# A change to a kernel

A Trainium2 kernel in raw Bass. Each change is traced through the code before it is run; then its result is given, and at the end why.

## The inputs

From the reference program:

~~~python
kernel_name = 'mk_recurrent_d1_jaxref_r8_7c90e2'
_drawn_inputs = setup_inputs
def setup_inputs(seed: int=0):
    np.random.seed(seed)
    _w = jnp.asarray
    def _L0_attn_setup():
        import jax, jax.numpy as jnp
        import numpy as np
        D_MODEL = 256
        NUM_HEADS = 16
        HEAD_DIM = D_MODEL // NUM_HEADS
        SCALE = HEAD_DIM ** (-0.5)
        ALPHA = 1.0
        key = jax.random.key(seed)
        ks = jax.random.split(key, 9)
        B, T = (2, 256)
        s = 0.02
        w = lambda k: jax.random.normal(k, (D_MODEL, D_MODEL), jnp.float32) * s
        b = lambda k: jax.random.normal(k, (D_MODEL,), jnp.float32) * s
        return {'x': jax.random.normal(ks[0], (B, T, D_MODEL), jnp.float32), 'q_w': w(ks[1]), 'q_b': b(ks[2]), 'k_w': w(ks[3]), 'k_b': b(ks[4]), 'v_w': w(ks[5]), 'v_b': b(ks[6]), 'o_w': w(ks[7]), 'o_b': b(ks[8])}
    _L0_attn_in = _L0_attn_setup()
    def _L0_ffn_setup():
        import jax, jax.numpy as jnp
        import numpy as np
        NUM_EXPERTS = 8
        HIDDEN = 256
        INTER = 256
        TOP_K = 2
        key = jax.random.key(seed)
        ks = jax.random.split(key, 7)
        hidden_states = jax.random.normal(ks[0], (4, 256, HIDDEN), dtype=jnp.float32)
        gate_w = jax.random.normal(ks[1], (HIDDEN, NUM_EXPERTS), dtype=jnp.float32) * 0.02
        fc1_w = jax.random.normal(ks[2], (NUM_EXPERTS, HIDDEN, INTER), dtype=jnp.float32) * 0.02
        fc1_b = jnp.zeros((NUM_EXPERTS, INTER), dtype=jnp.float32)
        fc2_w = jax.random.normal(ks[3], (NUM_EXPERTS, INTER, HIDDEN), dtype=jnp.float32) * 0.02
        fc2_b = jnp.zeros((NUM_EXPERTS, HIDDEN), dtype=jnp.float32)
        alpha = jax.random.normal(ks[4], (NUM_EXPERTS,), dtype=jnp.float32)
        return {'hidden_states': hidden_states, 'gate_w': gate_w, 'fc1_w': fc1_w, 'fc1_b': fc1_b, 'fc2_w': fc2_w, 'fc2_b': fc2_b, 'alpha': alpha}
    _L0_ffn_in = _L0_ffn_setup()
    _d = {'L0_attn_x': _L0_attn_in['x'], 'L0_attn_q_w': _L0_attn_in['q_w'], 'L0_attn_q_b': _L0_attn_in['q_b'], 'L0_attn_k_w': _L0_attn_in['k_w'], 'L0_attn_k_b': _L0_attn_in['k_b'], 'L0_attn_v_w': _L0_attn_in['v_w'], 'L0_attn_v_b': _L0_attn_in['v_b'], 'L0_attn_o_w': _L0_attn_in['o_w'], 'L0_attn_o_b': _L0_attn_in['o_b'], 'L0_ffn_gate_w': _L0_ffn_in['gate_w'], 'L0_ffn_fc1_w': _L0_ffn_in['fc1_w'], 'L0_ffn_fc1_b': _L0_ffn_in['fc1_b'], 'L0_ffn_fc2_w': _L0_ffn_in['fc2_w'], 'L0_ffn_fc2_b': _L0_ffn_in['fc2_b'], 'L0_ffn_alpha': _L0_ffn_in['alpha']}
    _x0 = _d['L0_attn_x']
    _d['L0_attn_x'] = jax.random.normal(jax.random.fold_in(jax.random.key(seed), 1), (4, 1024, 256), dtype=_x0.dtype)
    del _x0
    return _d
def setup_inputs(seed=0):
    import zlib
    import numpy as np
    out = dict(_drawn_inputs(seed))
    spreads = {'L0_ffn_fc1_b': (0.0, 0.8), 'L0_ffn_fc2_b': (0.0, 0.8)}
    factors = {'L0_attn_q_w': 8.0,
     'L0_attn_q_b': 8.0,
     'L0_attn_k_w': 8.0,
     'L0_attn_k_b': 8.0,
     'L0_attn_v_w': 8.0,
     'L0_attn_v_b': 8.0,
     'L0_attn_o_w': 8.0,
     'L0_attn_o_b': 8.0,
     'L0_ffn_gate_w': 8.0,
     'L0_ffn_fc1_w': 8.0,
     'L0_ffn_fc2_w': 8.0,
     'L0_ffn_alpha': 8.0}
    for name, (base, spread) in spreads.items():
        noise = np.random.default_rng([zlib.crc32(name.encode()), seed]).standard_normal(out[name].shape)
        drawn = base * np.exp(spread * noise) if base else spread * noise
        out[name] = jnp.asarray(drawn.astype(out[name].dtype))
    for name, factor in factors.items():
        out[name] = (out[name] * factor).astype(out[name].dtype)
    return out
~~~

## The kernel

This version passes the check below. Parts that the changes do not touch are left out, as marked.

~~~python
import concourse.bass as bass
from concourse import mybir
from contextlib import ExitStack
fp32 = mybir.dt.float32
bf16 = mybir.dt.bfloat16
i32 = mybir.dt.int32
ALU = mybir.AluOpType
ACT = mybir.ActivationFunctionType
# ... lines 9 to 14 stand in the diff
TB = T // P
NT = B * TB
HQ = 4
NQ = B * H // HQ
QF = HQ * HD
SCALE = HD ** -0.5
EPS = 1e-5
NEG = -3.0e38
BANK = 512
K_PART = (0, 0, 1, 1, 0, 2)
Q_PART = (0, 1, 0, 1, 2, 0)
NSPLIT = 3
DATA_ROWS = len(K_PART) * HD
DECAY_ROWS = (TB - 1) + 2
SCORE_ROWS = DATA_ROWS + DECAY_ROWS
# ... lines 30 to 32 left out
    width = P * (ib + 1)
    if width > BANK:
        PIECES += [(ib, 0, h, 1, BANK) for h in range(HQ)]
        width -= BANK
    PIECES += [(ib, P * (ib + 1) - width, h, BANK // width, width) for h in range(0, HQ, BANK // width)]
NP = len(PIECES)
TYPES = [[[(0, h, 0)] for h in range(HQ)]]
for jb in range(1, TB // 2):
    TYPES.append([[(jb, h, 0), (TB - jb, h, T - P * jb)] for h in range(HQ)])
TYPES.append([[(TB // 2, h, 0), (TB // 2, h + 1, T // 2)] for h in range(0, HQ, 2)])
NTY = len(TYPES)
UNITS = [(k, n, parts) for k, units in enumerate(TYPES) for n, parts in enumerate(units)]
NU = 2 * len(UNITS)
LAST_OF_TYPE = [2 * sum(len(u) for u in TYPES[:k + 1]) for k in range(NTY)]
SLOT = {(k, u): HQ * (k % 2) + ((u + 2) % HQ if k == 0 else u) for k, u, _ in UNITS}
# ... lines 48 to 54 stand in the diff
assert len(BATCH_STEP) == NTY
SHARES_STEP = 27
COUNTS_AT = 20
ROUTE_FROM = 3
EVACUATE = 5
AHEAD = 14
AHEAD_OF_MAXIMA = 4
PACE = 3
STORE_AT = 6
INVERT_ITEM = 4
def stream(ahead, more=2):
    items = [("piece", ahead, i) for i in range(AHEAD if ahead else 0, NP)]
    items += [("piece", ahead + 1, i) for i in range(AHEAD_OF_MAXIMA)] + [("maxima", ahead, 0)]
    items += [("piece", ahead + 1, i) for i in range(AHEAD_OF_MAXIMA, AHEAD)]
    return [item for item in items if item[1] <= more]
PRO = len(stream(0))
SKIP = 16
WIN = len(stream(1))
assert WIN % PIECE_BANKS == 0 and NU % SCORE_BANKS == 0 and WIN == NU + len(EXTRA_ITEM)
# ... lines 74 to 78 left out
PADS_WITH = FIRST_TAIL - 1
NORMALISE_FROM = (NU * (NQ - 2), NU * (NQ - 1))
SLOTS = (2 * B * T + E * (P - 1)) // P
CH = 4
INVERT_BESIDE = 5
TURN_BIAS = 1
STEP = 2 * CH
STRAIGHT = 3 * STEP
LOOP_END = (SLOTS - 1) // STEP
MOVES = [NT * r // (FIRST_TAIL - MOVE_FROM) for r in range(FIRST_TAIL - MOVE_FROM + 1)]
assert max(b - a for a, b in zip(MOVES, MOVES[1:])) <= CH
PIECE = 2 * P
A_PIECES = KT * T // PIECE
NORMALISE_BESIDE = range(24, 24 + A_PIECES)
CT = BANK // P
# ... lines 94 to 100 stand in the diff
DEEP = 4
PAIRS = TB // 2
assert DEEP == PAIRS
AHEAD_OF_PRODUCT = 2
def rnd_of(n, j):
    return n // CH if isinstance(n, int) else LOOP_ROUND[0] * (STEP // CH) + j // CH
LOOP_ROUND = [None]
def skewed(eng, stages):
    def straight(tiles):
        for n in tiles:
            for what, ahead in stages:
                if 0 <= n + ahead < SLOTS:
                    what(n + ahead, n + ahead)
    straight(range(-CH, STRAIGHT))
# ... lines 115 to 119 left out
    straight(range(LOOP_END * STEP, SLOTS))
# ... lines 121 to 125 left out
def items_at(i, n):
    steps = 8 * CHUNKS * (B - PLAIN)
    at = 8 * i + n
    count = lambda k: max(0, -(-(k - SKIP) * PRO // (steps - SKIP)))
    return count(at + 1) - count(at)
# ... lines 131 to 137 left out
        if m + AHEAD_OF_PRODUCT < NT // 2:
            ahead(m + AHEAD_OF_PRODUCT)
def attention_moe_kernel(nc, x, wqT, wkT, wvT, woT, qb, kb, vb, ob, gate, w1, b1, w2, b2, alpha,
                         ident_f, ident_b, mask_neg, mask_negT, before, k_rows, q_rows, numbers, empty_rows, out):
    x_t = x.rearrange("b (t p) d -> p (b t) d", p=P)
    out_t = out.rearrange("b (t p) d -> p (b t) d", p=P)
    ctx = ExitStack()
    with ctx:
        def sb(name, shape, dt=fp32):
            return ctx.enter_context(nc.sbuf_tensor(name, shape, dt))
        def sem(name):
            return ctx.enter_context(nc.semaphore(name))
        k_parts = nc.dram_tensor("k_parts", [NSPLIT, NQ * QF, T], bf16).ap()
        q_parts = nc.dram_tensor("q_parts", [NSPLIT, NQ * QF, T], bf16).ap()
        xn_dram = nc.dram_tensor("xn_dram", [B * T, D], fp32).ap()
# ... lines 153 to 161 stand in the diff
        y_t = y_dram[0:2 * B * T, :].rearrange("(t p k) d -> p t (k d)", p=P, k=2)
        wq_sb = sb("wq_sb", [P, KT, D])
        wk_sb = sb("wk_sb", [P, KT, D])
        wvg_sb = sb("wvg_sb", [P, KT, D + E])
        wo_sb = sb("wo_sb", [P, KT, D])
        qb_sb = sb("qb_sb", [P, KT])
        kb_sb = sb("kb_sb", [P, KT])
        kbs_sb = sb("kbs_sb", [P, KT])
        vb_sb = sb("vb_sb", [P, D])
        ob_sb = sb("ob_sb", [P, D])
        w1_sb = sb("w1_sb", [P, E * KT, D])
        w2_sb = sb("w2_sb", [P, E * KT, D])
        alpha_sb = sb("alpha_sb", [P, E])
        num_sb = sb("num_sb", [P, numbers.shape[1]])
        idf = sb("idf", [P, P])
        idb = sb("idb", [P, P], bf16)
        mask_sb = sb("mask_sb", [P, P], bf16)
        maskT_sb = sb("maskT_sb", [P, P], bf16)
        before_sb = sb("before_sb", [P, 2 * P], bf16)
        v_all = sb("v_all", [P, NQ, TB, QF])
        logits = sb("logits", [P, NT, E])
        weight = sb("weight", [P, NT, 2])
        slot = sb("slot", [P, NT, 2], i32)
# ... lines 185 to 193 stand in the diff
            words = cols if dt == fp32 else cols // 2
            a = arena[:, at[0]:at[0] + words]
            at[0] += words
            assert at[0] <= ARENA
            return a if dt == fp32 else a.bitcast(dt)
        def cut_parts():
            return [cut(NSPLIT * BANK, bf16).rearrange("p (s t) -> p s t", s=NSPLIT) for _ in range(4)]
        parts = [cut_parts()]
        xnT = [cut(KT * BANK).rearrange("p (k t) -> p k t", k=KT) for _ in range(CHUNKS)]
        last_parts = at[0]
        parts += [cut_parts()]
        after_probs = at[0]
        xb = [cut(CT * D).rearrange("p (t d) -> p t d", d=D) for _ in range(CHUNKS)]
        xnb = [cut(CT * D).rearrange("p (t d) -> p t d", d=D) for _ in range(CHUNKS)]
        whole = [[cut(BANK) for _ in range(4)] for _ in range(CHUNKS)]
        at[0] = ARENA - 2 * E * D
        gat = [cut(NT * E).rearrange("p (t e) -> p t e", e=E) for _ in range(6)]
        counts = cut(2 * NT * E).rearrange("p (h t e) -> p h t e", h=2, e=E)
        ahead_in, of_tile = counts[:, 0, :, :], counts[:, 1, :, :]
        col = [cut(NT) for _ in range(8)]
        need = cut(E * NT).rearrange("p (e k) -> p e k", e=E)
        ahead = cut(E * E).rearrange("p (e f) -> p e f", e=E)
        full = cut(SLOTS * (E - 1)).rearrange("p (n e) -> p n e", e=E - 1)
        some = [cut(E) for _ in range(3)]
        pad_f, past = [cut(E) for _ in range(2)]
        expert_f = cut(SLOTS)
        picked_b = cut(NT * E, bf16).rearrange("p (t e) -> p t e", e=E)
        tiles, base, upto = some
        upto_tile = gat[5]
        slot_f = cut(NT * 2).rearrange("p (t k) -> p t k", k=2)
        at[0] = 0
        probs = [cut(T) for _ in range(NSLOT)]
        assert at[0] == after_probs and HQ * T <= last_parts
        oT = cut(T)
        ob_rows = oT[:, 0:D].bitcast(bf16).rearrange("p (h d) -> p h d", h=2)
        ob_rest = oT[:, D:2 * D]
# ... lines 230 to 242 stand in the diff
        ysb = [cut(D) for _ in range(STEP)]
        assert at[0] <= NSLOT * T
        at[0] = after_moe = DEEP * 4 * D
        ya = [cut(4 * D).rearrange("p (t k d) -> p t k d", t=2, k=2) for _ in range(DEEP)]
        assert at[0] <= NSLOT * T
        at[0] = 0
        gsum = [cut(2 * D) for _ in range(DEEP)]
        so = [cut(2 * D) for _ in range(DEEP)]
        assert at[0] <= after_moe
        aug = sb("aug", [P, 2 * AUG, HQ, T], bf16)
        k_aug = [aug[:, n, :, :] for n in range(AUG)]
        q_aug = [aug[:, AUG + n, :, :] for n in range(AUG)]
        x_all = aug[:, :, :, :].rearrange("p a h t -> p (a h t)").bitcast(fp32)[:, 0:NT * D]
        x_all = x_all.rearrange("p (t d) -> p t d", d=D)
# ... lines 257 to 274 left out
        def score_bank(q, i):
            return bank(i % 6) if is_last(q) else bank(PIECE_BANKS + i % SCORE_BANKS)
        ident_in = sem("ident_in"); weights_in = sem("weights_in"); consts_in = sem("consts_in")
        bias_ready = sem("bias_ready"); wk_scaled = sem("wk_scaled")
        x_in = [sem(f"x_in{c}") for c in range(CHUNKS)]; rstd_ready = sem("rstd_ready")
        var_ready = sem("var_ready"); std_ready = sem("std_ready"); xn_ready = sem("xn_ready")
        xn_out = [sem(f"xn_out{c}") for c in range(CHUNKS)]
        xpose_done = sem("xpose_done"); xT_ready = sem("xT_ready")
        proj_done = sem("proj_done"); first_done = sem("first_done"); proj_out = sem("proj_out"); split_done = sem("split_done")
        parts_out = [sem(f"parts_out{c}") for c in range(CHUNKS)]
        v_done = sem("v_done"); v_out = sem("v_out")
        ln_step = sem("ln_step"); split_step = sem("split_step"); gate_step = sem("gate_step")
        m_step = sem("m_step")
        passed = sem("passed")
# ... lines 289 to 295 stand in the diff
        ones_set = sem("ones_set"); vq_ready = sem("vq_ready")
        aug_in = [sem(f"aug_in{n}") for n in range(AUG)]
        piece_done = sem("piece_done"); piece_used = sem("piece_used")
        m_split = sem("m_split"); mT_ready = sem("mT_ready"); m_in = sem("m_in")
        s_done = sem("s_done"); exp_done = sem("exp_done")
        pv_done = sem("pv_done"); o_out = sem("o_out")
        o_stored = sem("o_stored"); sums_in = sem("sums_in"); inverse_ready = sem("inverse_ready")
        inverse_out = sem("inverse_out"); inverse_in = sem("inverse_in"); a_normed = sem("a_normed")
        xg_in = [sem(f"xg_in{n}") for n in range(CH)]
        t1_done = sem("t1_done"); xgT_out = sem("xgT_out"); l1_done = sem("l1_done"); h_out = sem("h_out")
        g_done = sem("g_done"); w1_ready = sem("w1_ready"); l2_done = sem("l2_done")
        y_out = sem("y_out"); y_stored = [sem(f"y_stored{n}") for n in range(STEP)]
        x_all_in = sem("x_all_in"); a_in = [sem(f"a_in{b}") for b in range(B)]
        ya_in = [sem(f"ya_in{n}") for n in range(DEEP)]
        vb_turned = sem("vb_turned"); vb_out = sem("vb_out"); vb_done = sem("vb_done"); ob_step = sem("ob_step"); ob_split = sem("ob_split"); s_proj = sem("s_proj"); y_scaled = sem("y_scaled")
        gsum_done = sem("gsum_done"); silu_done = sem("silu_done"); sg_done = sem("sg_done")
        fin_done = sem("fin_done"); stored = sem("stored")
        SIDES = [(side, m) for side in range(2) for m in range(KT)]
        e_index = num_sb[:, 0:E]
        at_num = E
        multiples = num_sb[:, at_num:at_num + NT]
        at_num += NT
        is_ahead = num_sb[:, at_num:at_num + E * E].rearrange("p (e f) -> p e f", e=E)
        at_num += E * E
        tile_index = num_sb[:, at_num:at_num + SLOTS]
        at_num += SLOTS
        y_row_f = num_sb[:, at_num:at_num + 2 * NT]
        at_num += 2 * NT
        assert at_num == numbers.shape[1]
        def spread(ap, n):
            return bass.AP(ap.tensor, ap.offset, [list(x) for x in ap.ap] + [[0, n]])
        def over(ap, n):
            return bass.AP(ap.tensor, ap.offset, [list(ap.ap[0]), [0, n]] + [list(x) for x in ap.ap[1:]])
        def many_zeros(n):
            return bass.AP(zeros[:, :].tensor, zeros[:, :].offset,
                           [list(zeros[:, :].ap[0]), [0, n], [1, D]])
        best, first, second, gap, gexp, where, norm, low = col
        block = ctx.enter_context(nc.Block())
        @block.sync
        def _(sp):
            for c in range(CHUNKS):
                sp.sem_inc(parts_out[c], 16 * 4)
                sp.sem_inc(xn_out[c], 16)
            sp.sem_inc(o_stored, 16 * 2 * HQ)
            def load_x_chunk(b, c):
                sp.dma_start(xb[c], x_t[:, bass.ds(TB * b + CT * c, CT), :]).then_inc(x_in[c], 16)
            weights = lambda w: w.rearrange("(k p) n -> p k n", p=P)
            load_x_chunk(0, 0)
            sp.dma_start(idf[:, :], ident_f).then_inc(ident_in, 16)
            loads = {"wk": (wk_sb[:, :, :], weights(wkT)), "wq": (wq_sb[:, :, :], weights(wqT)),
                     "qb": (qb_sb[:, :], qb), "kb": (kb_sb[:, :], kb), "vb": (vb_sb[:, :], vb),
                     "wv": (wvg_sb[:, :, 0:D], weights(wvT)), "gate": (wvg_sb[:, :, D:D + E], weights(gate)),
                     "idb": (idb[:, :], ident_b), "mask": (mask_sb[:, :], mask_neg),
                     "maskT": (maskT_sb[:, :], mask_negT), "before": (before_sb[:, :], before),
                     "num": (num_sb[:, :], numbers), "alpha": (alpha_sb[:, :], alpha),
                     "wo": (wo_sb[:, :, :], weights(woT)), "ob": (ob_sb[:, :], ob)}
            for name in WEIGHTS:
                sp.dma_start(*loads[name]).then_inc(weights_in, 16)
            load_x_chunk(0, 1)
            for name in CONSTS:
                sp.dma_start(*loads[name]).then_inc(consts_in, 16)
# ... lines 357 to 363 stand in the diff
            def chunk(b, c, more):
                i = CHUNKS * b + c
                if more == 0:
                    load_maxima(0, 0)
                for n, (side, m) in enumerate(SIDES):
                    sp.wait_ge(split_done, 4 * i + n + 9)
                    dst = (k_parts, q_parts)[side]
                    sp.dma_start(dst[:, bass.ds(b * D + m * P, P), c * BANK:(c + 1) * BANK].rearrange("s p t -> p s t"),
                                 parts[c][n]).then_inc(parts_out[c], 16)
                    if b == PLAIN and c == 0 and n < 2:
                        if n == 0:
                            for half in range(CHUNKS):
                                sp.wait_ge(parts_out[half], 16 * 4 * (PLAIN + 1))
                        for g in range(6 * n, 6 * n + 6):
# ... lines 378 to 387 left out
            def load_rows(q, n, g):
                rows = slice(HD * (g // 2), HD * (g // 2 + 1))
                aug, src, part = ((k_aug, k_parts, K_PART), (q_aug, q_parts, Q_PART))[g % 2]
                sp.dma_start(aug[n][rows, :, :],
                             src[part[g // 2], bass.ts(q, QF), :].rearrange("(h d) t -> d h t", d=HD)
# ... lines 393 to 399 left out
            def store_quad(q):
                sp.wait_ge(o_out, q + 2)
                for h in range(HQ):
                    row = 2 * HD * h
                    sp.dma_start(a_dram[bass.ds(QF * q + HD * h, HD), :], oT[row:row + HD, :]).then_inc(o_stored, 16)
                    sp.dma_start(sum_dram[bass.ds(HQ * q + h, 1), :].rearrange("o (s w) -> o s w", s=HD),
# ... lines 406 to 415 left out
            def load_inverses(n, b):
# ... lines 417 to 420 left out
                for g in range(per):
                    row = inv_dram[KT * per * b + g:KT * per * b + g + 1, :]
                    sp.dma_start(inverse[HD * g:HD * (g + 1), :, :],
                                 bass.AP(row.tensor, row.offset, [[0, HD], [per * T, KT], [1, T]])
# ... lines 425 to 432 left out
            def window(q, n, also=lambda: None):
                for g in range(2 * len(K_PART)):
                    if g == STORE_AT and q > 0:
                        store_quad(q - 1)
                    if q + 2 < NQ:
                        sp.wait_ge(s_done, NU * q + 1 + PACE * g // 2)
# ... lines 439 to 444 left out
            for q in range(1, FIRST_TAIL):
# ... lines 446 to 452 left out
                else:
                    sp.wait_ge(routed, 1)
                    sp.wait_ge(pads_ready, 1)
                    for dst, src in ((b1_sb, b1), (b2_sb, b2)):
                        sp.dma_start(dst[:, per * t:per * (t + 1), :],
                                     src[:, per * t:per * (t + 1), :]).then_inc(moe_w_in, 16)
            def prepare_normalising():
                store_inverses(0, 0, B - 1)
                sp.wait_ge(vq_ready, HQ * (B - 1) + 1)
                load_a(0)
                load_inverses(0, 0)
            load_sums(0, B - 1)
            window(NQ - 3, (NQ - 3) % AUG, prepare_normalising)
            load_a(1)
            load_inverses(0, 1)
# ... lines 468 to 478 stand in the diff
            def load_x_pair(m):
                sp.dma_start(x_all[:, bass.ts(m, 2), :], x_t[:, bass.ts(m, 2), :]).then_inc(x_all_in, 16)
            rounds = SLOTS // CH
            straight = rounds - (NT // 2 - CH - 1)
            for n in range(CH, CH * straight):
                load_tile(n, n % CH)
                if n == 6:
                    store_quad(NQ - 1)
                elif n == 9:
                    load_sums(B - 1, B)
                elif n == 10:
                    load_a(B - 1)
                elif n == 14:
                    store_inverses(1, B - 1, B)
                elif n == 16:
                    load_inverses(1, B - 1)
                elif n >= CH * (straight - 1):
                    if n == CH * (straight - 1):
                        sp.wait_ge(s_done, NU * NQ + 1)
                    load_x_pair(n % CH)
            with sp.Fori(straight, rounds) as t:
                for j in range(CH):
                    load_tile(CH * t + j, j)
                load_x_pair(t + CH - straight)
            load_x_pair(NT // 2 - 1)
            for n in range(CH * rounds, SLOTS):
                load_tile(n, n % CH)
            def load_y(m, j):
                sp.dma_start(ya[j].rearrange("p t k d -> p t (k d)"), y_t[:, 2 * m:2 * m + 2, :]).then_inc(ya_in[j], 16)
            for j in range(STEP):
                sp.wait_ge(y_stored[j], 16 * len(range(j, SLOTS, STEP)))
            for j in range(PAIRS):
                load_y(j, j)
            sp.wait_ge(x_all_in, 16 * NT // 2)
            for m in range(NT // 2):
                if m + DEEP < NT // 2:
                    sp.wait_ge(gsum_done, m + 1)
                    load_y(m + DEEP, m % DEEP)
                sp.wait_ge(fin_done, m + 1)
                sp.dma_start(out_t[:, 2 * m:2 * m + 2, :], x_all[:, 2 * m:2 * m + 2, :]).then_inc(stored, 16)
            sp.wait_ge(stored, 16 * NT // 2)
# ... lines 520 to 526 stand in the diff
                i = CHUNKS * b + c
                for n in range(4):
# ... lines 529 to 538 stand in the diff
            def take_v(q, n):
                nc.gpsimd.tensor_copy(v_q[n][:, :, :, 0:HD],
                                      v_all[:, q, :, :].rearrange("p t (h d) -> p t h d", d=HD)
                                      ).then_inc(vq_ready, 1)
            def next_v(q, n):
                pool.wait_ge(pv_done, NTY * q + 3)
                take_v(q + 1, (n + 1) % AUG)
            pool.wait_ge(v_out, NT)
            take_v(0, 0)
            step = [0]
            def after(ins):
                step[0] += 1
                ins.then_inc(route_step, 1)
                pool.wait_ge(route_step, step[0])
            def total(dst, src):
                n = src.shape[-1]
                while n > 2:
                    half = (n + 1) // 2
                    after(nc.gpsimd.tensor_tensor(src[:, :, 0:n - half], src[:, :, 0:n - half], src[:, :, half:n],
                                                  ALU.add))
                    n = half
                after(nc.gpsimd.tensor_tensor(dst, src[:, :, 0], src[:, :, 1], ALU.add))
# ... lines 561 to 563 left out
            while by < NT:
                nc.gpsimd.tensor_copy(dst[:, 0:by, :], src[:, 0:by, :])
                after(nc.gpsimd.tensor_tensor(dst[:, by:, :], src[:, by:, :], src[:, 0:NT - by, :], ALU.add))
                src, dst, by = dst, src, 2 * by
            assert src is upto_tile
            pool.sem_inc(summed, 1)
            next_v(0, 0)
            pool.wait_ge(shares_ready, 1)
            for k, share in ((0, first), (1, low)):
                after(nc.gpsimd.tensor_tensor(gat[0], gat[1 + 2 * k], over(alpha_sb[:, :], NT), ALU.mult))
                total(where, gat[0])
                after(nc.gpsimd.tensor_tensor(weight[:, :, k], where, share, ALU.mult))
            after(nc.gpsimd.tensor_tensor(dst, src, of_tile, ALU.subtract))
            after(nc.gpsimd.tensor_tensor(dst, dst, ahead_in, ALU.add))
            pool.wait_ge(bases_ready, 1)
            after(nc.gpsimd.tensor_tensor(dst, dst, over(base, NT), ALU.add))
            for k in range(2):
                after(nc.gpsimd.tensor_tensor(gat[0], gat[1 + 2 * k], dst, ALU.mult))
                total(slot_f[:, :, k], gat[0])
            after(nc.gpsimd.tensor_copy(slot[:, :, :], slot_f))
# ... lines 584 to 592 stand in the diff
                        out_offset=bass.IndirectOffsetOnAxis(ap=pad_slot[:, e:e + 1], axis=0)).then_inc(xs_zero, 16)
            def normalise(b, n):
                if b < len(NORMALISE_FROM):
                    pool.wait_ge(exp_done, NORMALISE_FROM[b] + 2 * n + SCORE_BANKS + 1)
                if n == 0:
                    pool.wait_ge(inverse_in, 16 * P // HD * (b + 1))
                    pool.wait_ge(a_in[b], 16)
                k, cols = n * PIECE // T, slice(n * PIECE % T, n * PIECE % T + PIECE)
                ins = nc.gpsimd.tensor_tensor(a_all[:, b, k, cols], a_all[:, b, k, cols], inverse[:, k, cols], ALU.mult)
                if n == A_PIECES - 1:
# ... lines 603 to 633 stand in the diff
                    next_v(q, q % AUG)
                for n in range(A_PIECES):
                    normalise(b, n)
            pool.wait_ge(table_in, 16)
            for n in range(SLOTS):
                if n in NORMALISE_BESIDE:
                    normalise(B - 1, n - NORMALISE_BESIDE[0])
                pool.wait_ge(y_out, n + 3)
                nc.gpsimd.indirect_dma_start(
                    out=y_dram, in_=ysb[n % STEP], in_offset=None,
                    out_offset=bass.IndirectOffsetOnAxis(ap=y_row_of[:, n:n + 1], axis=0)).then_inc(y_stored[n % STEP], 16)
        @block.scalar
        def _(act):
            act.sem_inc(proj_out, 2)
            act.sem_inc(exp_done, SCORE_BANKS)
# ... lines 649 to 668 left out
            def take_values(i, b, c, t):
                act.wait_ge(v_done, 4 * i + t + 1)
                nc.scalar.activation(v_all[:, bass.ts(b, HQ), CT * c + t, :],
# ... lines 672 to 710 left out
            def window(q, first=False):
                for i in range(NU):
# ... lines 713 to 722 left out
                    act.wait_ge(s_done, NU * q + i + 2)
                    nc.scalar.activation(probs[SLOT[k, u]][:, half], score_bank(q, i), ACT.Exp).then_inc(exp_done, 1)
# ... lines 725 to 733 left out
            def x_evacuate(n, j):
                act.wait_ge(t1_done, n + 1 + CH)
                nc.scalar.activation(xgT[j % CH], bank(j % 2)[:, 0:D], ACT.Copy).then_inc(xgT_out, 1)
            def gelu(n, j):
                act.wait_ge(h_out, n + 3)
                nc.scalar.activation(hid[j % CH], hid[j % CH], ACT.Gelu).then_inc(g_done, 1)
            def take_weights(n, j):
                e = act.value_load(tile_expert[0:1, bass.ds(n, 1)], min_val=0, max_val=E - 1)
# ... lines 742 to 744 left out
                nc.scalar.activation(w1_now[j % 2], w1_sb[:, bass.ds(e * KT, KT), :], ACT.Copy).then_inc(w1_ready, 1)
# ... lines 746 to 763 left out
        def _(dve):
# ... lines 765 to 767 left out
            def statistics(i, b, c):
# ... lines 769 to 780 left out
                nc.vector.tensor_scalar(veps[:, :], mv[:, c, :, 1], EPS, None, ALU.add).then_inc(var_ready, 1)
# ... lines 782 to 787 left out
            def rest(i, c, n):
# ... lines 789 to 791 left out
                nc.vector.scalar_tensor_tensor(whole[c][n], bank(4 + n % 2), (kbs_sb, qb_sb)[side][:, m:m + 1],
                                               parts[c][n][:, 0, :], ALU.add, ALU.subtract).then_inc(proj_out, 1)
# ... lines 794 to 860 left out
            ahead_of_windows = iter(list(enumerate(stream(0))))
            def next_items(i):
                def after_step(n):
                    for _ in range(items_at(i, n)):
                        s, item = next(ahead_of_windows)
# ... lines 866 to 878 left out
            def choose(values, top, chosen):
# ... lines 880 to 885 left out
                after(nc.vector.scalar_tensor_tensor(gat[0], gat[0], float(E), index, ALU.mult, ALU.add))
# ... lines 887 to 894 left out
            def choose_experts():
# ... lines 896 to 898 left out
                after(nc.vector.scalar_tensor_tensor(gat[2], gat[1], NEG, logits[:, :, :], ALU.mult, ALU.add))
# ... lines 900 to 903 left out
                nc.vector.tensor_tensor(picked_b[:, :, :], gat[1], gat[3], ALU.add).then_inc(picked, 1)
            def place_bases():
                dve.wait_ge(gexp_ready, 1)
                after(nc.vector.tensor_scalar(norm, gexp, 1.0, None, ALU.add))
# ... lines 908 to 917 left out
                after(nc.vector.tensor_reduce(tiles, need, AX.X, ALU.add))
# ... lines 919 to 923 left out
                after(nc.vector.tensor_reduce(base, ahead, AX.X, ALU.add))
                yield
                settled()
                after(nc.vector.tensor_tensor(upto, base, tiles, ALU.add))
                nc.vector.tensor_scalar(base, base, float(P), None, ALU.mult).then_inc(bases_ready, 1)
            def place_tiles():
                settled()
                dve.wait_ge(bases_ready, 1)
                after(nc.vector.tensor_tensor(full, spread(tile_index, E - 1), over(upto[:, 0:E - 1], SLOTS),
# ... lines 933 to 935 left out
                after(nc.vector.tensor_reduce(expert_f, full, AX.X, ALU.add))
# ... lines 937 to 939 left out
                row = y_row_f[:, 0:1]
                rows_of_all = bass.AP(row.tensor, row.offset, [list(row.ap[0]), [0, E]])
                after(nc.vector.tensor_tensor(pad_f, base, upto_tile[:, NT - 1, :], ALU.add))
                yield
                settled()
                after(nc.vector.scalar_tensor_tensor(pad_f, rows_of_all, 0.5, pad_f, ALU.mult, ALU.add))
                yield
                settled()
                after(nc.vector.tensor_scalar(upto, upto, float(P), None, ALU.mult))
# ... lines 949 to 953 left out
                after(nc.vector.tensor_scalar(past, e_index, float(P), float(SLOTS * P), ALU.mult, ALU.add))
                yield
                settled()
                after(nc.vector.scalar_tensor_tensor(past, rows_of_all, 0.5, past, ALU.mult, ALU.add))
# ... lines 958 to 965 left out
                nc.vector.tensor_copy(pad_slot[:, :], pad_f).then_inc(pads_ready, 1)
            def follow(q, beside=iter(()), begin=0, every=1):
                for i, item in enumerate(items_of(q)):
                    if i >= begin and (i - begin) % every == 0:
                        next(beside, None)
# ... lines 971 to 988 left out
            def h_evacuate(n, j):
                e = dve.value_load(tile_expert[0:1, bass.ds(n, 1)], min_val=0, max_val=E - 1)
                dve.wait_ge(l1_done, n + 1)
                nc.vector.tensor_tensor(hid[j % CH], bank(2 + j % 2)[:, 0:D], b1_sb[:, e, :], ALU.add).then_inc(h_out, 1)
            def split_output_bias():
                dve.wait_ge(o_stored, 16 * 2 * HQ * (NQ + 1))
                dve.wait_ge(vb_done, 1)
                nc.vector.tensor_tensor(ob_sb[:, :], ob_sb[:, :], bank(5)[:, 0:D], ALU.add).then_inc(ob_step, 1)
# ... lines 997 to 1009 left out
            def y_evacuate(n, j):
# ... lines 1011 to 1018 left out
                e = dve.value_load(tile_expert[0:1, bass.ds(n, 1)], min_val=0, max_val=E - 1)
# ... lines 1020 to 1024 left out
                nc.vector.tensor_tensor(ysb[j % STEP], bank(6 + j % 2)[:, 0:D], b2_sb[:, e, :], ALU.add).then_inc(y_out, 1)
# ... lines 1026 to 1029 left out
            def add_second(m):
                j = m % DEEP
                dve.wait_ge(y_scaled, m + 1)
                for i in range(2):
                    part = gsum[j][:, i * D:(i + 1) * D]
                    ins = nc.vector.scalar_tensor_tensor(part, ya[j][:, i, 1, :], weight[:, 2 * m + i, 1:2],
                                                         part, ALU.mult, ALU.add)
# ... lines 1037 to 1044 left out
            def add_input(m):
                tokens = x_all[:, 2 * m:2 * m + 2, :]
                dve.wait_ge(sg_done, m + 1)
                nc.vector.tensor_tensor(tokens, tokens, so[m % DEEP].rearrange("p (t d) -> p t d", d=D),
                                        ALU.add).then_inc(fin_done, 1)
# ... lines 1050 to 1058 left out
        def _(pe):
# ... lines 1060 to 1062 left out
            pe.sem_inc(t1_done, CH)
# ... lines 1064 to 1136 left out
            def half_unit(q, n, i):
                k, u, unit = UNITS[i // 2]
                begin, end = i % 2 * BANK, (i % 2 + 1) * BANK
                if not is_last(q):
                    pe.wait_ge(exp_done, NU * q + i + 1)
                elif i >= SCORE_BANKS:
                    pe.wait_ge(exp_done, NU * q + i + 1 - SCORE_BANKS)
                elif i == 0:
                    pe.wait_ge(piece_used, LAST_ITEM + PIECE_BANKS)
                for jb, h, col0 in unit:
                    lo, hi = max(begin, col0), min(end, col0 + T - P * jb)
# ... lines 1148 to 1167 left out
            def send_batch(q, n, k):
# ... lines 1169 to 1171 left out
                pe.wait_ge(exp_done, NU * q + LAST_OF_TYPE[k] + SCORE_BANKS)
# ... lines 1173 to 1177 left out
            def window(q, n, base, items, first=False):
                sent = 0
                pe.wait_ge(m_in, 48 * q + 48)
                for i in range(NU):
# ... lines 1182 to 1189 left out
                    elif NU + i in BATCH_STEP and not first:
                        send_batch(q - 1, (n - 1) % AUG, BATCH_STEP.index(NU + i))
            pe.wait_ge(consts_in, 16 * NCONST)
            ahead_of_windows = iter(list(enumerate(stream(0))))
            def next_items(i):
                def after_step(n):
                    for _ in range(items_at(i, n)):
                        s, item = next(ahead_of_windows)
# ... lines 1198 to 1206 left out
            for g, step in enumerate(BATCH_STEP):
                if step >= NU:
# ... lines 1209 to 1212 left out
            def x_transpose(n, j):
                pe.wait_ge(xg_in[j % CH], 16 * rnd_of(n, j) + 16)
                for k in range(KT):
                    ins = nc.tensor.transpose(bank(j % 2)[:, k * P:(k + 1) * P], xg[j % CH][:, k * P:(k + 1) * P],
# ... lines 1217 to 1219 left out
            def second_expert(n, j):
                chosen[2] = pe.value_load(tile_expert[0:1, bass.ds(n, 1)], min_val=0, max_val=E - 1)
            def hidden(n, j):
# ... lines 1223 to 1225 left out
                for m in range(KT):
                    for k in range(KT):
                        ins = nc.tensor.matmul(bank(2 + j % 2)[:, m * P:(m + 1) * P],
                                               w1_now[j % 2][:, k, m * P:(m + 1) * P], xgT[j % CH][:, k * P:(k + 1) * P],
                                               start=(k == 0), stop=(k == KT - 1))
                ins.then_inc(l1_done, 1)
            def expert_out(n, j):
# ... lines 1233 to 1247 left out
                for k in range(KT):
                    ins = nc.tensor.matmul(bank(6 + j % 2)[:, 0:D], hid[j % CH][:, k * P:(k + 1) * P],
# ... lines 1250 to 1252 left out
            pe.wait_ge(y_out, SLOTS + 2)
# ... lines 1254 to 1267 left out
def kernel(**inputs):
# ... lines 1269 to 1276 left out
    pos = np.arange(T)
    tile, within = pos // P, pos % P
    border = np.arange(1, TB)[:, None]
    k_rows = np.concatenate([(tile[None] >= border).astype(np.float32), -within[None], np.ones((1, T))])
    q_rows = np.concatenate([-P * (tile[None] < border).astype(np.float32), np.ones((1, T)), within[None],
                             -np.ones((NSPLIT, T))])
    heads = lambda a: np.ascontiguousarray(np.broadcast_to(a[:, None, :], (a.shape[0], HQ, T))).astype(bf)
    low = np.tril(np.ones((P, P), bool))
    ahead = np.tril(np.ones((E, E)), -1).reshape(-1)
    shape_numbers = np.concatenate([np.arange(E), P * np.arange(NT), ahead, np.arange(SLOTS)])
    row = np.arange(P)[:, None]
    y_rows = 2 * (P * np.repeat(np.arange(NT), 2)[None] + row) + np.tile(np.arange(2), NT)[None]
    numbers = np.concatenate([rows(shape_numbers, P), y_rows], axis=1)
    args = {
        "x": block_("L0_attn_x"),
        "wqT": block_("L0_attn_q_w").T,
        "wkT": block_("L0_attn_k_w").T,
        "wvT": block_("L0_attn_v_w").T,
        "woT": block_("L0_attn_o_w").T,
        "qb": block_("L0_attn_q_b").reshape(KT, P).T,
        "kb": block_("L0_attn_k_b").reshape(KT, P).T,
# ... lines 1298 to 1309 left out
        "mask_negT": np.where(low.T, 0.0, NEG).astype(bf),
        "before": np.concatenate([np.triu(np.ones((P, P)), 1), np.ones((P, P))], axis=1).astype(bf),
# ... lines 1312 to 1314 left out
        "empty_rows": (2 * B * T + np.arange(SLOTS * P, dtype=np.int32))[:, None],
# ... lines 1316 to 1318 left out
    for name, a in args.items():
        a = np.ascontiguousarray(a)
        arrays[f"in_{name}"] = a
        aps.append(nc.dram_tensor(f"in_{name}", a.shape, mybir.dt.from_np(a.dtype), kind="ExternalInput").ap())
    out = nc.dram_tensor("out", (B, T, D), fp32, kind="ExternalOutput").ap()
# ... lines 1324 to 1326 left out
~~~

## The check

Each version is built for the chip and then run in the instruction-level simulator with its race detector on. The run must end, and the outputs must be finite and agree with the reference within bounds. A version can fail by a data race, a semaphore race, a deadlock, NaN or inf, wrong values, a read of memory that it has not written, or a refusal by the build. The simulator fills memory that was never written with NaN and refuses most reads of bytes that still belong to an earlier tile.

## Change 1, to the kernel above

~~~diff
--- before.py
+++ after.py
@@ -9,6 +9,7 @@
 AX = mybir.AxisListType
 P = 128
 B, T, D = 4, 1024, 256
+W = D + 1
 H, HD = 16, 16
 E = 8
 KT = D // P
@@ -48,7 +49,7 @@
 NSLOT = 2 * HQ
 BATCH_STEP = (10, 18, 26, 34, NU + 2)
 EXTRA_ITEM = (6, 14, 30)
-BETWEEN_BATCHES = (1, 3, 5, 9, 11, 13, 17, 19, 21, 25, 27, 29)
+BETWEEN_BATCHES = ((2, 5, 10), (17, 21, 27))
 COUNTS_STEP = 22
 MAXIMA_STEP = 26
 PIECE_BANKS = SCORE_BANKS = 3
@@ -94,7 +95,7 @@
 CHUNKS = 2
 assert CHUNKS * CT == TB
 PLAIN = 1
-ZERO_TILES = 8
+ZERO_TILES = E
 WEIGHTS = ("wk", "wq", "qb", "kb", "vb", "wv", "gate")
 CONSTS = ("idb", "mask", "maskT", "before", "num", "alpha", "wo", "ob")
 NCONST = len(CONSTS) + 2 * AUG
@@ -153,9 +154,8 @@
         a_dram = nc.dram_tensor("a_dram", [B * D, T], fp32).ap()
         sum_dram = nc.dram_tensor("sum_dram", [NQ * HQ, T], fp32).ap()
         inv_dram = nc.dram_tensor("inv_dram", [NQ * HQ, T], fp32).ap()
-        slot_dram = nc.dram_tensor("slot_dram", [P * SLOTS, 1], i32).ap()
-        xs_dram = nc.dram_tensor("xs_dram", [(SLOTS + E) * P, D], fp32).ap()
-        y_dram = nc.dram_tensor("y_dram", [2 * B * T + SLOTS * P, D], fp32).ap()
+        xs_dram = nc.dram_tensor("xs_dram", [(SLOTS + E) * P, W], fp32).ap()
+        y_dram = nc.dram_tensor("y_dram", [2 * B * T + 2 * E * P, D], fp32).ap()
         xn_t = xn_dram.rearrange("(t p) d -> p t d", p=P)
         xs_t = xs_dram.rearrange("(n p) d -> p n d", p=P)
         a_f = a_dram.rearrange("(b k p) t -> p b k t", k=KT, p=P)
@@ -185,9 +185,11 @@
         tile_expert = sb("tile_expert", [P, SLOTS], i32)
         y_row_of = sb("y_row_of", [P, SLOTS], i32)
         y_row = sb("y_row", [P, NT, 2], i32)
-        zeros = sb("zeros", [P, D])
+        zeros = sb("zeros", [P, W])
         pad_slot = sb("pad_slot", [P, E], i32)
-        ARENA = 16 * 1024
+        spare_f = sb("spare_f", [P, E, 2])
+        spare = sb("spare", [P, E, 2], i32)
+        ARENA = 16 * 1024 + CH
         arena = sb("arena", [P, ARENA])
         at = [0]
         def cut(cols, dt=fp32):
@@ -230,13 +232,13 @@
         vb_wide = probs[NSLOT - 1][:, T - D:T]
         ob_parts = oT[:, 2 * D:2 * D + NSPLIT * D // 2].bitcast(bf16).rearrange("p (s d) -> p s d", s=NSPLIT)
         inverse = cut(KT * T).rearrange("p (k t) -> p k t", k=KT)
-        x_move = cut(CH * D).rearrange("p (t d) -> p t d", d=D)
+        x_move = cut(CH * W).rearrange("p (t d) -> p t d", d=W)
         assert at[0] <= ARENA - 2 * E * D
         at[0] = ARENA - 2 * E * D
         b1_sb = cut(E * D).rearrange("p (e n) -> p e n", e=E)
         b2_sb = cut(E * D).rearrange("p (e n) -> p e n", e=E)
         at[0] = 0
-        xg = [x_move[:, j, :] for j in range(CH)]
+        xg = [x_move[:, j, 0:D] for j in range(CH)]
         xgT = [cut(D) for _ in range(CH)]
         hid = [cut(D) for _ in range(CH)]
         w1_now = [cut(KT * D).rearrange("p (k n) -> p k n", k=KT) for _ in range(2)]
@@ -289,7 +291,7 @@
         gap_ready = sem("gap_ready"); gexp_ready = sem("gexp_ready")
         picked = sem("picked"); counts_out = sem("counts_out"); shares_ready = sem("shares_ready")
         route_step = sem("route_step"); summed = sem("summed"); bases_ready = sem("bases_ready"); routed = sem("routed")
-        zeros_set = sem("zeros_set"); pads_ready = sem("pads_ready"); xs_zero = sem("xs_zero"); table_out = sem("table_out")
+        zeros_set = sem("zeros_set"); pads_ready = sem("pads_ready"); xs_zero = sem("xs_zero")
         rows_ready = sem("rows_ready"); x_moved = sem("x_moved"); scattered = sem("scattered")
         table_in = sem("table_in")
         moe_w_in = sem("moe_w_in")
@@ -357,7 +359,6 @@
             for n in range(AUG):
                 sp.dma_start(k_aug[n][DATA_ROWS:SCORE_ROWS], k_rows).then_inc(consts_in, 16)
                 sp.dma_start(q_aug[n][DATA_ROWS:ALL_ROWS], q_rows).then_inc(consts_in, 16)
-            sp.dma_start(slot_dram, empty_rows).then_inc(table_out, 16)
             def store_normalised(i, b, c):
                 sp.wait_ge(xn_ready, i + 1)
                 sp.dma_start(xn_t[:, bass.ds(TB * b + CT * c, CT), :], xnb[c]).then_inc(xn_out[c], 16)
@@ -468,11 +469,11 @@
             window(NQ - 2, (NQ - 2) % AUG)
             load_a(2)
             load_inverses(0, 2)
-            sp.wait_ge(scattered, 16 * 4 * NT)
-            sp.wait_ge(xs_zero, 16 + 16 * E)
+            sp.wait_ge(scattered, 16 * 2 * NT)
+            sp.wait_ge(xs_zero, 32 + 16 * E)
             def load_tile(n, j):
                 sp.wait_ge(t1_done, n + 1)
-                sp.dma_start(xg[j], xs_dram[bass.ts(n, P), :]).then_inc(xg_in[j], 16)
+                sp.dma_start(xg[j], xs_dram[bass.ts(n, P), 0:D]).then_inc(xg_in[j], 16)
             for j in range(CH):
                 load_tile(j, j)
             window(NQ - 1, (NQ - 1) % AUG)
@@ -520,7 +521,7 @@
         @block.gpsimd
         def _(pool):
             pool.sem_inc(split_done, 8)
-            nc.gpsimd.memset(zeros[:, :], 0.0).then_inc(zeros_set, 1)
+            nc.gpsimd.memset(zeros[:, 0:D], 0.0).then_inc(zeros_set, 1)
             for n in range(AUG):
                 nc.gpsimd.memset(v_q[n][:, :, :, HD:2 * HD], 1.0).then_inc(ones_set, 1)
             def chunk(b, c):
@@ -529,10 +530,16 @@
                     pool.wait_ge(split_step, 4 * i + n + 1)
                     nc.gpsimd.tensor_tensor(parts[c][n][:, 2, :], whole[c][n], parts[c][n][:, 1, :],
                                             ALU.subtract).then_inc(split_done, 1)
-            pool.wait_ge(zeros_set, 1)
-            pool.dma_start(xs_t[:, SLOTS - ZERO_TILES:SLOTS, :], many_zeros(ZERO_TILES)).then_inc(xs_zero, 16)
             pool.wait_ge(consts_in, 16 * NCONST)
             nc.gpsimd.tensor_copy(y_row[:, :, :], y_row_f.rearrange("p (t k) -> p t k", k=2)).then_inc(rows_ready, 1)
+            nc.gpsimd.tensor_scalar(spare_f[:, :, :], y_row_f[:, 0:2 * E].rearrange("p (t k) -> p t k", k=2),
+                                    float(2 * B * T), None, ALU.add).then_inc(zeros_set, 1)
+            pool.wait_ge(zeros_set, 2)
+            nc.gpsimd.tensor_copy(spare[:, :, :], spare_f[:, :, :]).then_inc(zeros_set, 1)
+            pool.wait_ge(zeros_set, 3)
+            pool.dma_start(xs_t[:, SLOTS - ZERO_TILES:SLOTS, 0:D], many_zeros(ZERO_TILES)).then_inc(xs_zero, 16)
+            pool.dma_start(xs_t[:, SLOTS - ZERO_TILES:SLOTS, D:W], spare[:, :, 0:1].bitcast(fp32),
+                           allow_slow_non_contiguous=True).then_inc(xs_zero, 16)
             with pool.Fori(0, B) as b:
                 for c in range(CHUNKS):
                     chunk(b, c)
@@ -584,9 +591,11 @@
             pool.sem_inc(routed, 1)
             next_v(1, 1)
             def clear_pads():
-                pool.wait_ge(xs_zero, 16)
                 pool.wait_ge(pads_ready, 1)
                 for e in range(E):
+                    pool.wait_ge(xs_zero, 32 + 16 * e)
+                    nc.gpsimd.tensor_copy(zeros[:, D:W].bitcast(i32), spare[:, e, 1:2]).then_inc(zeros_set, 1)
+                    pool.wait_ge(zeros_set, 4 + e)
                     pool.wait_ge(exp_done, NU * (PADS_WITH + 1) + 3 * e + SCORE_BANKS + 1)
                     nc.gpsimd.indirect_dma_start(
                         out=xs_dram, in_=zeros[:, :], in_offset=None,
@@ -603,31 +612,29 @@
                     ins.then_inc(a_normed, 1)
             for c in range(CHUNKS):
                 pool.wait_ge(xn_out[c], 16 * (B + 1))
-            pool.wait_ge(table_out, 16)
             pool.wait_ge(rows_ready, 1)
             for q in range(MOVE_FROM, FIRST_TAIL):
                 r = q - MOVE_FROM
                 first_tile, count = MOVES[r], MOVES[r + 1] - MOVES[r]
-                pool.dma_start(x_move[:, 0:count, :], xn_t[:, first_tile:first_tile + count, :]).then_inc(x_moved, 16)
+                pool.dma_start(x_move[:, 0:count, 0:D], xn_t[:, first_tile:first_tile + count, :]).then_inc(x_moved, 16)
                 next_v(q, q % AUG)
                 pool.wait_ge(x_moved, 16 * r + 16)
-                between = iter(BETWEEN_BATCHES)
-                for s in range(count):
-                    for k in range(2):
-                        pool.wait_ge(exp_done, NU * q + next(between) + SCORE_BANKS + 1)
-                        where_to = slot[:, first_tile + s, k:k + 1]
+                for k in range(2):
+                    pool.wait_ge(scattered, 16 * (2 * first_tile + k * count))
+                    nc.gpsimd.tensor_copy(x_move[:, 0:count, D:W].bitcast(i32),
+                                          y_row[:, first_tile:first_tile + count, k:k + 1]).then_inc(rows_ready, 1)
+                    pool.wait_ge(rows_ready, 2 * r + k + 2)
+                    for s in range(count):
+                        pool.wait_ge(exp_done, NU * q + BETWEEN_BATCHES[k][s] + SCORE_BANKS + 1)
                         nc.gpsimd.indirect_dma_start(
                             out=xs_dram, in_=x_move[:, s, :], in_offset=None,
-                            out_offset=bass.IndirectOffsetOnAxis(ap=where_to, axis=0)).then_inc(scattered, 16)
-                        pool.wait_ge(exp_done, NU * q + next(between) + SCORE_BANKS + 1)
-                        nc.gpsimd.indirect_dma_start(
-                            out=slot_dram, in_=y_row[:, first_tile + s, k:k + 1], in_offset=None,
-                            out_offset=bass.IndirectOffsetOnAxis(ap=where_to, axis=0)).then_inc(scattered, 16)
+                            out_offset=bass.IndirectOffsetOnAxis(ap=slot[:, first_tile + s, k:k + 1], axis=0)
+                            ).then_inc(scattered, 16)
                 if q == PADS_WITH:
                     clear_pads()
-                pool.wait_ge(scattered, 16 * 4 * (first_tile + count))
-            pool.wait_ge(xs_zero, 16 + 16 * E)
-            pool.dma_start(y_row_of[:, :], slot_dram.rearrange("(n p) o -> p (n o)", p=P),
+                pool.wait_ge(scattered, 16 * 2 * (first_tile + count))
+            pool.wait_ge(xs_zero, 32 + 16 * E)
+            pool.dma_start(y_row_of[:, :].bitcast(fp32), xs_t[:, 0:SLOTS, D:W].rearrange("p n o -> p (n o)"),
                            allow_slow_non_contiguous=True).then_inc(table_in, 16)
             for b, q in enumerate(range(FIRST_TAIL, NQ)):
                 if q < NQ - 1:
~~~

### Trace

1. Diff, in order.
   - `W = D + 1` = 257.
   - `BETWEEN_BATCHES`: 12 flat numbers become two rows of three.
   - `ZERO_TILES = E`: still 8.
   - `slot_dram` goes, `xs_dram` rows widen to W, and `y_dram` gets 2·B·T + 2·E·P rows.
   - `zeros` widens, `spare_f` and `spare` are new, and `ARENA` grows by 4 words.
   - `x_move` is cut with W, and `xg` is its 0:D part.
   - `table_out` and its load go.
   - SP waits for `scattered` 16·2·NT and `xs_zero` 32+16E, and loads columns 0:D.
   - Pool: memset of 0:D, `spare` built, two fill DMAs, pads tagged per expert, scatters tagged per k, and `y_row_of` read from column D of `xs`.

2. Arena. Two `cut_parts` of 3072 words and two `xnT` of 1024 put `after_probs` at 8192; `probs` also ends there. `oT` ends at 9216, `inverse` at 11264, and `x_move` at 11264+4·257 = 12292. The limit is ARENA−2·E·D = 16388−4096 = 12292, so the assertion holds exactly. `whole` spans 12288 to 16384, under 16388. The `gat` set is 1536+512+256+256+64+497+24+16+71+128+64 = 3424 words, under 4096. SBUF growth is under 200 bytes.

3. New overlap: `x_move`'s last four words share 12288..12291 with `whole[0][0]`. Could the chunk phase still read those? Pool's last reader raises `split_done`, SP waits for it before storing the parts, and those parts feed the quads whose `exp_done` Pool awaits. The routing scratch overlays `whole` as well, and `summed`, `shares_ready` and `bases_ready` come earlier. The overlap is separated in time by a chain of semaphores.

4. `spare`. `y_row_f[:,0:16]` is 2(128t+p)+k for t 0..7, and adding 8192 gives 8192..10239. `y_dram` has 8192+2048 = 10240 rows, so the last index fits. All values are below 2^24, hence exact. `zeros_set`: memset and tensor_scalar give 2, the wait is 2, the copy makes 3, and the wait is 3. `num_sb` is covered by `consts_in`, awaited just before. Both operands are in SBUF, which Pool can access.

5. Initial fill. `many_zeros(8)` reads rows of `zeros` at the new pitch, 256 words, all memset. The second DMA takes `[128,8,1]` to `[128,8,1]`, the bits of int32 as fp32. It is a copy with equal dtypes, so the small integers (subnormal as floats) travel unchanged. Two DMAs give `xs_zero` 32, and no waiter stops at 16. The fill now follows `consts_in`, which SP issues without waiting for Pool, so no cycle arises.

6. Does every one of the 71 slot tiles get a row number? SLOTS = (8192+1016)//128 = 71, so the fill covers tiles 63..70. With 8192 assignments, at least 64 tiles are used, so every unused tile is in the filled set. In used tiles, positions past an expert's count get the pad scatter. Real rows use numbers below 8192, unused tiles even spares and pads odd spares, so no two live slots collide. The Trainium skill's DMA page warns that indices repeated in one indirect DMA keep one writer; here they are distinct.

7. `clear_pads`. At e=0 the wait is 32 (both fills), the copy raises `zeros_set` to 4, the wait is 4, then the scatter. At e=1 the wait is 48, so the scatter has landed before `zeros[:, D:W]` is rewritten; then 5. At e=7 the wait is 144, then 11. The final total is 32+128 = 160, as SP and Pool expect. Column D is written before its first read, although the memset no longer touches it.

8. Scatters. The old list of 12 served at most three tiles, four entries per tile, in passing code; MOVES is unchanged, so `BETWEEN_BATCHES[k][s]` is in range. For r=0 and count 2: k=0 waits for 0, copies, `rows_ready` becomes 2, wait 2. Two scatters bring `scattered` to 32. k=1 waits for 32, copies, `rows_ready` 3, wait 3; two more reach 64 = 16·2·2. For r=1: waits 64, `rows_ready` 4 and so on. The last ends at 16·2·32 = 1024, SP's value. Thus column D is never overwritten under a scatter, and the next load waits too. NU is 36, so step 27 lies inside the window.

9. Ordering of fill and real scatters: `pool.wait_ge(xs_zero, 16)` stood only in `clear_pads` before as well, after the first scatters. Could a scatter into tiles 63..70 meet the fills? The Trainium skill says that one queue does not order two DMAs. In the old kernel the fill of `xs` likewise had no `xs_zero` wait before the first scatters; only the number column had `table_out` before its scatters, and that wait is gone. In time the fills precede attention windows, so values are safe; whether the detector objects rests on how it orders one Pool queue, and the same pair on columns 0:D passed in the old version. This gap stays a small residual risk.

10. `y_row_of` is read after all scatters and all pads, by the two waits above it. The view `p n o -> p (n o)` merges a size-1 axis, as the removed form did. SP's `load_tile` writes `x_move` only after `scattered` 1024, so the last scatter is done. `xg[j]` starts at 257j words, which is 4-byte aligned, the fp32 rule of the Trainium skill's SBUF page. `y_stored` counts are untouched.

11. Weighing. All counts agree, the arena meets its limit exactly, and each new column has a writer before its reader. The riskiest new access is the rewriting of column D of `x_move` between k=0 and k=1, closed by `pool.wait_ge(scattered, 16 * (2 * first_tile + k * count))`. The fill against scatter gap is the only remaining doubt. The forecast is a pass.

Verdict before the run: it passes the check (chance of passing: 80 in 100).

### Result

The version passed the check.

## Why change 1 passed

A near version failed with a data race:

~~~text
RaceCondition: Single-core race (core 0)
WRITE(y_dram) without proper synchronization with prior op WRITE(y_dram) that updates y_stored2 to 144, but this WRITE only waited on y_stored2 >= 128. Both are SDMA packets (numbered per (queue, engine) ring, over the whole run, in the order their producers registered them): prior is packet #151 on SWDGE queue 0 (qPoolDynamic) engine 5; current is packet #152 on SWDGE queue 0 (qPoolDynamic) engine 0: different SDMA engines of one queue, and nothing but a waited semaphore orders packets across engines. Remedy: wait the earlier DMA's semaphore before issuing the later one, or keep every packet  [cut]
[cut]
~~~

From that version to this one (the hunks that bear on the fault; 4 others are left out):

~~~diff
--- before.py
+++ after.py
@@ -156,5 +156,5 @@
         inv_dram = nc.dram_tensor("inv_dram", [NQ * HQ, T], fp32).ap()
         xs_dram = nc.dram_tensor("xs_dram", [(SLOTS + E) * P, W], fp32).ap()
-        y_dram = nc.dram_tensor("y_dram", [2 * B * T + 2 * P, D], fp32).ap()
+        y_dram = nc.dram_tensor("y_dram", [2 * B * T + 2 * E * P, D], fp32).ap()
         xn_t = xn_dram.rearrange("(t p) d -> p t d", p=P)
         xs_t = xs_dram.rearrange("(n p) d -> p n d", p=P)
@@ -188,5 +188,6 @@
         zeros = sb("zeros", [P, W])
         pad_slot = sb("pad_slot", [P, E], i32)
-        spare_row = sb("spare_row", [P, 1])
+        spare_f = sb("spare_f", [P, E, 2])
+        spare = sb("spare", [P, E, 2], i32)
         ARENA = 16 * 1024 + CH
         arena = sb("arena", [P, ARENA])
@@ -532,9 +533,12 @@
             pool.wait_ge(consts_in, 16 * NCONST)
             nc.gpsimd.tensor_copy(y_row[:, :, :], y_row_f.rearrange("p (t k) -> p t k", k=2)).then_inc(rows_ready, 1)
-            nc.gpsimd.tensor_scalar(spare_row[:, :], y_row_f[:, 0:1], float(2 * B * T), None, ALU.add).then_inc(zeros_set, 1)
+            nc.gpsimd.tensor_scalar(spare_f[:, :, :], y_row_f[:, 0:2 * E].rearrange("p (t k) -> p t k", k=2),
+                                    float(2 * B * T), None, ALU.add).then_inc(zeros_set, 1)
             pool.wait_ge(zeros_set, 2)
-            nc.gpsimd.tensor_copy(zeros[:, D:W].bitcast(i32), spare_row[:, :]).then_inc(zeros_set, 1)
+            nc.gpsimd.tensor_copy(spare[:, :, :], spare_f[:, :, :]).then_inc(zeros_set, 1)
             pool.wait_ge(zeros_set, 3)
-            pool.dma_start(xs_t[:, SLOTS - ZERO_TILES:SLOTS, :], many_zeros(ZERO_TILES)).then_inc(xs_zero, 16)
+            pool.dma_start(xs_t[:, SLOTS - ZERO_TILES:SLOTS, 0:D], many_zeros(ZERO_TILES)).then_inc(xs_zero, 16)
+            pool.dma_start(xs_t[:, SLOTS - ZERO_TILES:SLOTS, D:W], spare[:, :, 0:1].bitcast(fp32),
+                           allow_slow_non_contiguous=True).then_inc(xs_zero, 16)
             with pool.Fori(0, B) as b:
                 for c in range(CHUNKS):
@@ -588,7 +592,9 @@
             next_v(1, 1)
             def clear_pads():
-                pool.wait_ge(xs_zero, 16)
                 pool.wait_ge(pads_ready, 1)
                 for e in range(E):
+                    pool.wait_ge(xs_zero, 32 + 16 * e)
+                    nc.gpsimd.tensor_copy(zeros[:, D:W].bitcast(i32), spare[:, e, 1:2]).then_inc(zeros_set, 1)
+                    pool.wait_ge(zeros_set, 4 + e)
                     pool.wait_ge(exp_done, NU * (PADS_WITH + 1) + 3 * e + SCORE_BANKS + 1)
                     nc.gpsimd.indirect_dma_start(
~~~

In the near version every unused slot and pad took its row number from one `spare_row[:, :]`, 2·B·T+2p, a single spare row per partition. Scatters of different tiles into `y_dram` therefore named the same rows. They signal different `y_stored` semaphores, and no Pool wait covers every earlier store. `y_stored2` reaches 144 with its ninth store, tile 2+8·8 = 66. The later write had waited only for 128. The message does not name that second tile; likely it is a later tile of 67 to 70 holding spare rows. The rule, from the message and the Trainium skill's DMA page, is that only a waited semaphore orders packets on different engines.

Here `spare` holds 8192+2(128t+p)+k. The fill gives tile 63+t the even rows, `spare[:, :, 0:1]`. The pads of expert e get the odd rows, `spare[:, e, 1:2]`. Each expert's pad DMA names a partition once, so live slots name distinct rows, and the largest, 10239, fits the 10240 rows. The kernel before the change had the same separation: `empty_rows` preset one row per slot. `xs_zero` at 32+16·e keeps each tag in place until its scatter has landed. The spare rows lie outside `y_dram[0:2 * B * T, :]`, so the near fault concerned rows that nothing reads back.

The trace in hindsight. The forecast was right. Steps 4, 6 and 7 decided it: even and odd spare numbers keep the rows distinct, and the tag is rewritten only after the previous pad scatter. Step 9 rests the detector's answer on how it orders one Pool queue, and the near message does not bear that clause out. Step 6 rests on left-out lines for `pad_slot`. Step 8 takes a count of two for the first trip, while `MOVE_FROM` and `FIRST_TAIL` are not printed. The result settles step 9's doubt about fill against scatter for this checker only. The near message shows that one Pool queue does not order packets across engines, so the queue alone does not protect that pair. A chip was not run.

To carry over. When a table of preset destination rows is replaced by tags carried with the data, check that padding and unused slots still get distinct rows wherever no wait or explicit drain covers the earlier scatter.
